# A change to a kernel

A Trainium2 kernel in Tile for eight cores. Each change is traced through the code before it is run; then its result is given, and at the end why.

## The inputs

From the reference program:

~~~python
kernel_name = 'mk_seq_postln_d1_jaxref_r8_c4c50a'
~~~

The reference program's inputs, by name, type and shape, before any split over the cores:

~~~text
L0_attn_x: bfloat16 [2, 1024, 256]
L0_attn_w_aq: bfloat16 [4, 4, 256, 128]
L0_attn_w_ak: bfloat16 [4, 256, 128]
L0_attn_w_av: bfloat16 [4, 256, 128]
L0_attn_w_ao: bfloat16 [4, 4, 128, 256]
L0_ffn_gate_w: bfloat16 [256, 64]
L0_ffn_bias: bfloat16 [64]
L0_ffn_w_gate: bfloat16 [64, 256, 96]
L0_ffn_w_up: bfloat16 [64, 256, 96]
L0_ffn_w_down: bfloat16 [64, 96, 256]
L0_ffn_ws_gate: bfloat16 [256, 96]
L0_ffn_ws_up: bfloat16 [256, 96]
L0_ffn_ws_down: bfloat16 [96, 256]
~~~

## The kernel

This version passes the check below.

~~~python
from contextlib import ExitStack
import numpy as np
import ml_dtypes
from concourse import mybir, bass
from concourse.kernels.custom_comms import mesh
F32 = mybir.dt.float32
F16 = mybir.dt.float16
BF = mybir.dt.bfloat16
A = mybir.AluOpType
AF = mybir.ActivationFunctionType
AX = mybir.AxisListType
G8 = [list(range(8))]
ET = mybir.EngineType
SCALE = float(128.0 ** -0.5)
def input_shard_spec():
    all3 = ("core_a", "core_b", "hbm")
    grp = ("core_b", "hbm")
    return {
        "L0_attn_x": ("core_a", None, None),
        "L0_attn_w_aq": (grp, None, None, None),
        "L0_attn_w_ak": (grp, None, None),
        "L0_attn_w_av": (grp, None, None),
        "L0_attn_w_ao": (grp, None, None, None),
        "L0_ffn_w_gate": (all3, None, None),
        "L0_ffn_w_up": (all3, None, None),
        "L0_ffn_w_down": (all3, None, None),
    }
def _bc(ap, d, n):
    shp = list(ap.shape)
    shp[d] = n
    return ap.broadcast_to(shp)
def _constants():
    bf = ml_dtypes.bfloat16
    pos = np.arange(1024, dtype=np.float32)[:, None]
    fr = np.power(np.float32(10000.0), -np.arange(64, dtype=np.float32) / np.float32(64))[None, :]
    ang = (pos * fr.astype(np.float32)).astype(np.float32)
    cos = np.cos(ang).astype(np.float32).T
    sin = np.sin(ang).astype(np.float32).T
    c = {}
    cs = np.stack([np.concatenate([cos, cos], 0), np.concatenate([-sin, sin], 0)], 1)
    c["cs0"] = np.ascontiguousarray(cs[:, :, 0:256]).reshape(128, 512)
    c["cs1"] = np.ascontiguousarray(cs[:, :, 256:512]).reshape(128, 512)
    c["cs2"] = np.ascontiguousarray(cs[:, :, 512:768]).reshape(128, 512)
    c["cs3"] = np.ascontiguousarray(cs[:, :, 768:1024]).reshape(128, 512)
    c["idf"] = np.eye(128, dtype=np.float32)
    c["idb"] = np.concatenate([np.eye(128), 0.25 * np.eye(128)], 1).astype(bf)
    k = np.arange(128)[:, None]
    m = np.arange(128)[None, :]
    c["tri"] = np.concatenate([k < m, k == m, np.ones((128, 128), bool)], 1).astype(np.float16)
    c["iota"] = np.tile(np.tile(np.arange(48) - 2047, 8)[None, :], (128, 1)).astype(np.float16)
    r = np.arange(8)
    p = np.arange(128)
    own = np.arange(2)[None, :, None] * 1024 + p[None, None, :] * 8 + r[:, None, None]
    c["own"] = np.tile(own.reshape(8, 1, 256), (1, 128, 1)).astype(np.float16)
    tid = np.arange(2)[None, None, :] * 1024 + p[:, None, None] * 8 + r[None, :, None]
    c["tid"] = tid.reshape(128, 16).astype(np.float16)
    sl = np.arange(3)[None, :] * 128 + p[:, None]
    c["sel8"] = (sl[:, :, None] // 48 == np.arange(8)).astype(np.float32).reshape(128, 24)
    return c
def _segments():
    out, j = [], 0
    for c in range(3):
        for e in range(8):
            a, b = max(e * 48, c * 128), min(e * 48 + 48, c * 128 + 128)
            if a < b:
                out.append((c, j, e, a - c * 128, b - a, a))
                j += 1
    return out
def _moe(tc, nc, sb, wk, outs, d):
    idh, hz = d["idh"], d["hz"]
    rr, gw, biasf, mhalf, idb, idf, tri, iota, tid, sel8, own = (d[k] for k in "rr gw biasf mhalf idb idf tri iota tid sel8 own".split())
    wsg, wsu, wsd, weg, weu, wed = (d[k] for k in "wsg wsu wsd weg weu wed".split())
    V, G, S, T = nc.vector, nc.gpsimd, nc.scalar, nc.tensor
    with tc.sbuf_pool(name="mo", bufs=1) as mo, tc.psum_pool(name="ps2", bufs=1) as ps, ExitStack() as es:
        es.enter_context(tc.manual_schedule(engines={ET.PE, ET.DVE, ET.Activation}))
        def psT(name, shape=(128, 512), dt=F32):
            return ps.tile(list(shape), dt, name=name, tag="T", bufs=2)
        def psG(name, shape=(128, 512), dt=F32):
            return ps.tile(list(shape), dt, name=name, tag="G", bufs=3)
        def psY(name, shape=(128, 512), dt=F32):
            return ps.tile(list(shape), dt, name=name, tag="Y", bufs=2)
        wps = ps.tile([128, 512], F32, name="wps")
        idr = idb
        def warm(n):
            for _ in range(n):
                T.matmul(wps[:], idr, wed_w, start=True, stop=True)
        wed_w = weg[:].rearrange("p e k f -> p (e k f)")[:, 0:512]
        z = sb.tile([128, 2, 256], F32, name="z")
        za = sb.tile([128, 2, 256], F32, name="za")
        zb = sb.tile([128, 256], F32, name="zb")
        V.tensor_tensor(out=za[:, 0, :], in0=rr[:, 0, :], in1=rr[:, 1, :], op=A.add)
        G.tensor_tensor(out=zb[:], in0=rr[:, 6, :], in1=rr[:, 7, :], op=A.add)
        V.tensor_tensor(out=za[:, 1, :], in0=rr[:, 4, :], in1=rr[:, 5, :], op=A.add)
        V.tensor_tensor(out=z[:, 0, :], in0=rr[:, 2, :], in1=rr[:, 3, :], op=A.add)
        V.tensor_tensor(out=z[:, 0, :], in0=z[:, 0, :], in1=za[:, 0, :], op=A.add)
        def stats(zt, b, tag):
            st = wk.tile([128, nc.vector.BN_STATS_DIM], F32, name="st")
            mv = sb.tile([128, nc.vector.BN_AGGR_DIM], F32, name="mv" + tag)
            ve = wk.tile([128, 1], F32, name="ve")
            rstd = sb.tile([128, 1], F32, name="rstd" + tag)
            V.bn_stats(out=st[:], in_=zt)
            V.bn_aggr(out=mv[:], in_=st[:])
            V.tensor_scalar(out=ve[:], in0=mv[:, 1:2], scalar1=1e-5, scalar2=None, op0=A.add)
            G.tensor_tensor(out=rstd[:], in0=ve[:], in1=mhalf[:, 0:1], op=A.pow)
            return mv, rstd
        zT = sb.tile([128, 2, 2, 128], F32, name="zT")
        mvs = [stats(z[:, 0, :], 0, "a0")]
        V.tensor_tensor(out=z[:, 1, :], in0=zb[:], in1=za[:, 1, :], op=A.add)
        mvs.append(stats(z[:, 1, :], 1, "a1"))
        for b in range(2):
            pt = psT("zt", (128, 256))
            for k in range(2):
                T.transpose(pt[:, k * 128:(k + 1) * 128], z[:, b, k * 128:(k + 1) * 128], idf[:])
            S.copy(out=zT[:, b, :, :].rearrange("p k t -> p (k t)"), in_=pt[:])
        lgs = []
        for b in range(2):
            lg = psY("lg")
            for k in range(2):
                T.matmul(lg[:, 0:64], zT[:, b, k, :], gw[:, k, :], start=(k == 0), stop=(k == 1))
            lgs.append(lg)
        warm(8)
        sc = sb.tile([128, 2, 64], F32, name="sc")
        for b in range(2):
            S.activation(out=sc[:, b, :], in_=lgs[b][:, 0:64], func=AF.Sigmoid, scale=mvs[b][1][:])
        sil = wk.tile([128, 1], F32, name="sil")
        S.activation(out=sil[:], in_=mhalf[:, 0:1], func=AF.Silu)
        x1h = sb.tile([128, 2, 256], F16, name="x1h")
        for b in range(2):
            V.tensor_scalar(out=x1h[:, b, :], in0=z[:, b, :], scalar1=mvs[b][0][:, 0:1], scalar2=mvs[b][1][:], op0=A.subtract, op1=A.mult)
        xaw = mo.tile([128, 8, 2, 265], F16, name="xaw")
        mesh.tile_mesh_allgather_device(tc, xaw[:, :, :, 0:256], x1h[:], "R p b m -> S p R b m", replica_groups=G8, stream="x")
        sbt = sb.tile([128, 2, 64], F32, name="sbt")
        V.tensor_tensor(out=sbt[:], in0=sc[:], in1=_bc(biasf[:].unsqueeze(1), 1, 2), op=A.add)
        g8 = sb.tile([128, 16, 8], F32, name="g8")
        sbg = sbt[:].rearrange("p b (g e) -> p (b g) e", g=8)
        for g in range(16):
            V.max(out=g8[:, g, :], in_=sbg[:, g, :])
        gs = sb.tile([128, 2, 8], F32, name="gs")
        V.tensor_tensor(out=gs[:].rearrange("p b g -> p (b g)").unsqueeze(2), in0=g8[:, :, 0:1], in1=g8[:, :, 1:2], op=A.add)
        gm = sb.tile([128, 2, 8], F32, name="gm")
        for b in range(2):
            V.max(out=gm[:, b, :], in_=gs[:, b, :])
        pen = sb.tile([128, 2, 8], F32, name="pen")
        V.tensor_tensor(out=pen[:], in0=gs[:], in1=_bc(gm[:, :, 3:4], 2, 8), op=A.is_lt)
        tmp = sb.tile([128, 2, 64], F32, name="tmp")
        V.scalar_tensor_tensor(out=tmp[:].rearrange("p b (g e) -> p (b g) e", g=8), in0=_bc(pen[:].rearrange("p b g -> p (b g)").unsqueeze(2), 2, 8), scalar=-1e30, in1=sbg, op0=A.mult, op1=A.add)
        tm = sb.tile([128, 2, 8], F32, name="tm")
        for b in range(2):
            V.max(out=tm[:, b, :], in_=tmp[:, b, :])
        sel = sb.tile([128, 8, 2, 8], F16, name="sel")
        V.tensor_tensor(out=sel[:].rearrange("p s b e -> p b s e"), in0=tmp[:].rearrange("p b (s e) -> p b s e", s=8), in1=_bc(_bc(tm[:, :, 5:6], 2, 8).unsqueeze(3), 3, 8), op=A.is_ge)
        sa = mo.tile([128, 8, 16], F16, name="sa")
        mesh.tile_mesh_alltoall_device(tc, sa[:], sel[:].rearrange("p s b e -> p s (b e)"), replica_groups=G8)
        wsl = sb.tile([128, 2, 64], F32, name="wsl")
        V.tensor_tensor(out=wsl[:].rearrange("p b (s e) -> p b s e", s=8), in0=sc[:].rearrange("p b (s e) -> p b s e", s=8), in1=sel[:].rearrange("p s b e -> p b s e"), op=A.mult)
        wsum = sb.tile([128, 2], F32, name="wsum")
        V.tensor_reduce(out=wsum[:].unsqueeze(2), in_=wsl[:], axis=AX.X, op=A.add)
        V.reciprocal(out=wsum[:], in_=wsum[:])
        wn = sb.tile([128, 8, 2, 8], F16, name="wn")
        for b in range(2):
            V.tensor_scalar(out=wn[:, :, b, :], in0=wsl[:, b, :].rearrange("p (s e) -> p s e", s=8), scalar1=wsum[:, b:b + 1], scalar2=2.5, op0=A.mult, op1=A.mult)
        wa = mo.tile([128, 8, 16], F16, name="wa")
        mesh.tile_mesh_alltoall_device(tc, wa[:], wn[:].rearrange("p s b e -> p s (b e)"), replica_groups=G8, stream="w")
        x1T = sb.tile([128, 2, 256], F16, name="x1T")
        pt = psG("x1t", (128, 2, 256), F16)
        for k in range(2):
            for b in range(2):
                T.transpose(pt[:, k, b * 128:(b + 1) * 128], x1h[:, b, k * 128:(k + 1) * 128], idh[:])
        S.copy(out=x1T[:], in_=pt[:])
        pg = psG("pg")
        pu = psG("pu")
        for k in range(2):
            T.matmul(pg[0:96, 0:256], wsg[:, k, :], x1T[:, k, :], start=(k == 0), stop=(k == 1))
        for k in range(2):
            T.matmul(pu[0:96, 0:256], wsu[:, k, :], x1T[:, k, :], start=(k == 0), stop=(k == 1))
        warm(8)
        gsh = sb.tile([96, 256], F32, name="gsh")
        hs = sb.tile([96, 256], BF, name="hs")
        S.activation(out=gsh[:], in_=pg[0:96, 0:256], func=AF.Silu)
        V.tensor_tensor(out=hs[:], in0=pu[0:96, 0:256], in1=gsh[:], op=A.mult)
        x1 = sb.tile([128, 2, 256], F32, name="x1")
        for b in range(2):
            V.tensor_scalar(out=x1[:, b, :], in0=z[:, b, :], scalar1=mvs[b][0][:, 0:1], scalar2=mvs[b][1][:], op0=A.subtract, op1=A.mult)
        L3, I1, ON = (tri[:, i * 128:(i + 1) * 128] for i in range(3))
        pp = psT("pp", (128, 8, 16))
        for k in range(8):
            T.matmul(pp[:, k:8, :], I1, sa[:, 0:8 - k, :], start=(k == 0), stop=False, skip_group_check=True)
        tot = sb.tile([128, 16], F16, name="tot")
        with nc.allow_low_precision("counts up to 8 are exact in fp16"):
            V.tensor_reduce(out=tot[:].unsqueeze(2), in_=sa[:].rearrange("p r f -> p f r"), axis=AX.X, op=A.add)
        T.matmul(pp[:], L3, _bc(tot[:].unsqueeze(1), 1, 8), start=False, stop=False, skip_group_check=True)
        T.matmul(pp[:, :, 8:16], ON, _bc(tot[:, 0:8].unsqueeze(1), 1, 8), start=False, stop=True, skip_group_check=True)
        posm = sb.tile([128, 128, 2], F16, name="posm")
        V.scalar_tensor_tensor(out=posm[:], in0=_bc(sa[:].rearrange("p r f -> p (r f)").unsqueeze(2), 2, 2), scalar=-2048.0, in1=_bc(pp[:].rearrange("p r f -> p (r f)").unsqueeze(2), 2, 2), op0=A.mult, op1=A.add)
        G.tensor_copy(out=xaw[:, :, :, 264:265].rearrange("p r b o -> p (r b) o"), in_=tid[:].unsqueeze(2))
        G.tensor_copy(out=xaw[:, :, :, 256:264], in_=wa[:].rearrange("p r (b e) -> p r b e", b=2))
        gp = [psG("gp%d" % c) for c in range(3)]
        iov = iota[:].rearrange("p (e s o) -> p e s o", e=8, o=2)
        for a in range(16):
            selm = mo.tile([128, 8, 24, 2], F16, name="selm", bufs=4)
            V.tensor_tensor(out=selm[:], in0=_bc(posm[:, a * 8:a * 8 + 8, :].unsqueeze(2), 2, 24), in1=iov, op=A.is_equal)
            sf = selm[:].rearrange("p e s o -> p (e s o)")
            for c in range(3):
                T.matmul(gp[c][:, 0:265], sf[:, c * 128:(c + 1) * 128], xaw[:, a // 2, a % 2, :], start=(a == 0), stop=(a == 15))
        xg = sb.tile([128, 3, 256], F16, name="xg")
        S.copy(out=xg[:, 0, :], in_=gp[0][:, 0:256])
        V.tensor_copy(xg[:, 1, :], gp[1][:, 0:256])
        S.copy(out=xg[:, 2, :], in_=gp[2][:, 0:256])
        tslot = sb.tile([128, 3], F16, name="tslot")
        wm = sb.tile([128, 3, 8], F32, name="wm")
        wslot = sb.tile([128, 3], F32, name="wslot")
        for c in range(3):
            V.tensor_copy(tslot[:, c:c + 1], gp[c][:, 264:265])
        ta = mo.tile([128, 8, 3], F16, name="ta")
        mesh.tile_mesh_allgather_device(tc, ta[:], tslot[:], "R p f -> S p R f", replica_groups=G8, stream="w")
        xgT = sb.tile([128, 2, 384], F16, name="xgT")
        for k in range(2):
            pt = psT("xgt", (128, 384), F16)
            for c in range(3):
                T.transpose(pt[:, c * 128:(c + 1) * 128], xg[:, c, k * 128:(k + 1) * 128], idh[:])
            if k == 0:
                V.tensor_copy(xgT[:, k, :], pt[:])
            else:
                S.copy(out=xgT[:, k, :], in_=pt[:])
        for c in range(3):
            V.tensor_tensor(out=wm[:, c, :], in0=gp[c][:, 256:264], in1=sel8[:, c * 8:c * 8 + 8], op=A.mult)
        V.tensor_reduce(out=wslot[:].unsqueeze(2), in_=wm[:], axis=AX.X, op=A.add)
        pg, pu = psY("peg"), psY("peu")
        for e in range(8):
            es_ = slice(e * 48, (e + 1) * 48)
            for w, p in ((weg, pg), (weu, pu)):
                for k in range(2):
                    T.matmul(p[0:96, es_], w[:, e, k, :], xgT[:, k, es_], start=(k == 0), stop=(k == 1))
        warm(3)
        ge = sb.tile([96, 384], F32, name="ge")
        S.activation(out=ge[:], in_=pg[0:96, 0:384], func=AF.Silu)
        for (c, j, e, col, w, s0) in _segments():
            V.tensor_tensor(out=hz[:, j, col:col + w], in0=pu[0:96, s0:s0 + w], in1=ge[:, s0:s0 + w], op=A.mult)
        do = sb.tile([128, 3, 256], BF, name="do")
        da = mo.tile([128, 3, 8, 256], BF, name="da")
        for c in range(3):
            pd = psG("pd")
            sg = [x for x in _segments() if x[0] == c]
            for i, (_, j, e, col, w, s0) in enumerate(sg):
                T.matmul(pd[:, 0:256], hz[:, j, :], wed[:, e, :], start=(i == 0), stop=(i == len(sg) - 1))
            S.activation(out=do[:, c, :], in_=pd[:, 0:256], func=AF.Copy, scale=wslot[:, c:c + 1])
            mesh.tile_mesh_allgather_device(tc, da[:, c], do[:, c, :], "R p f -> S p R f", replica_groups=G8, stream="d%d" % c)
        taf = sb.tile([128, 24], F32, name="taf")
        V.tensor_copy(taf[:], ta[:].rearrange("p r c -> p (r c)"))
        ct = mo.tile([128, 3, 8, 256], BF, name="ct")
        for c in range(3):
            for r in range(8):
                V.tensor_scalar(out=ct[:, c, r, :], in0=own[:], scalar1=taf[:, r * 3 + c:r * 3 + c + 1], scalar2=None, op0=A.is_equal)
        warm(6)
        yp = [psY("y0"), psY("y1")]
        for b in range(2):
            T.matmul(yp[b][:, 0:256], hs[:, b * 128:(b + 1) * 128], wsd[:], start=True, stop=False)
        z3 = sb.tile([128, 2, 256], F32, name="z3")
        fin = sb.tile([128, 2, 256], BF, name="fin")
        fa = mo.tile([128, 2, 8, 256], BF, name="fa")
        ov = outs[0].rearrange("b (p r) m -> b p (r m)", r=8)
        for c in range(3):
            for b in range(2):
                for r in range(8):
                    T.matmul(yp[b][:, 0:256], ct[:, c, r, b * 128:(b + 1) * 128], da[:, c, r, :], start=False, stop=(c == 2 and r == 7))
        for b in range(2):
            V.tensor_tensor(out=z3[:, b, :], in0=yp[b][:, 0:256], in1=x1[:, b, :], op=A.add)
            mv, rstd = stats(z3[:, b, :], b, "b%d" % b)
            V.tensor_scalar(out=fin[:, b, :], in0=z3[:, b, :], scalar1=mv[:, 0:1], scalar2=rstd[:], op0=A.subtract, op1=A.mult)
            mesh.tile_mesh_allgather_device(tc, fa[:, b], fin[:, b, :], "R p f -> S p R f", replica_groups=G8, stream="d%d" % b)
            fv = fa[:, b].rearrange("p r m -> p (r m)")
            nc.sync.dma_start(out=ov[b, 0:64], in_=fv[0:64])
            nc.scalar.dma_start(out=ov[b, 64:128], in_=fv[64:128])
def kernel(tc, ins, outs):
    nc = tc.nc
    cd = {k: nc.inline_tensor(v, name="kc_" + k) for k, v in _constants().items()}
    x_in = ins["L0_attn_x"]
    wq_in, wk_in, wv_in, wo_in = (ins["L0_attn_w_" + s] for s in ("aq", "ak", "av", "ao"))
    with tc.sbuf_pool(name="sb", bufs=1) as sb, tc.sbuf_pool(name="wk", bufs=2) as wk, ExitStack() as att:
        at = att.enter_context(tc.sbuf_pool(name="at", bufs=1))
        ps = att.enter_context(tc.psum_pool(name="ps", bufs=1))
        def const(name, dt, eng, pool=None):
            tl = (pool or sb).tile([128, cd[name].shape[1]], dt, name="c_" + name)
            eng.dma_start(out=tl[:], in_=cd[name][:, :])
            return tl
        xn = at.tile([128, 8, 256], BF, name="xn")
        xv = x_in.rearrange("b (t p) m -> p (b t) m", p=128)
        wk_s = at.tile([128, 2, 128], BF, name="wk_s")
        wkr_s = at.tile([128, 2, 128], BF, name="wkr_s")
        wv_s = at.tile([128, 2, 128], BF, name="wv_s")
        wq_s = at.tile([128, 4, 2, 128], BF, name="wq_s")
        wqr_s = at.tile([128, 4, 2, 128], BF, name="wqr_s")
        nc.sync.dma_start(out=xn[:, 0:4, :], in_=xv[:, 0:4, :])
        idb2 = const("idb", BF, nc.scalar)
        idb, idq = idb2[:, 0:128], idb2[:, 128:256]
        nc.scalar.dma_start(out=wq_s[:], in_=wq_in.rearrange("g h (k p) d -> p (g h) k d", p=128))
        nc.sync.dma_start(out=wk_s[:], in_=wk_in.rearrange("g (k p) d -> p (g k) d", p=128))
        cs = [const("cs0", F32, nc.sync, at)]
        nc.sync.dma_start(out=wv_s[:], in_=wv_in.rearrange("g (k p) d -> p (g k) d", p=128))
        cs.append(const("cs1", F32, nc.sync, at))
        nc.sync.dma_start(out=xn[:, 4:8, :], in_=xv[:, 4:8, :])
        cs.append(const("cs2", F32, nc.sync, at))
        cs.append(const("cs3", F32, nc.sync, at))
        idf = const("idf", F32, nc.sync)
        wo_s = at.tile([128, 4, 256], BF, name="wo_s")
        nc.sync.dma_start(out=wo_s[:], in_=wo_in.rearrange("g h d m -> d (g h) m"))
        gw_b = sb.tile([128, 2, 64], BF, name="gw_b")
        nc.sync.dma_start(out=gw_b[:], in_=ins["L0_ffn_gate_w"].rearrange("(k p) e -> p k e", p=128))
        bias_b = sb.tile([128, 64], BF, name="bias_b")
        nc.sync.dma_start(out=bias_b[:], in_=_bc(ins["L0_ffn_bias"][:].unsqueeze(0), 0, 128))
        tri = const("tri", F16, nc.sync)
        iota = const("iota", F16, nc.sync)
        tid = const("tid", F16, nc.sync)
        sel8 = const("sel8", F32, nc.sync)
        pid = nc.sync.partition_id()
        own = sb.tile([128, 256], F16, name="own")
        nc.sync.dma_start(out=own[:], in_=cd["own"][bass.ds(pid, 1), :, :].rearrange("r p f -> (r p) f"))
        wsg = sb.tile([128, 2, 96], BF, name="wsg")
        wsu = sb.tile([128, 2, 96], BF, name="wsu")
        wsd = sb.tile([96, 256], BF, name="wsd")
        nc.sync.dma_start(out=wsg[:], in_=ins["L0_ffn_ws_gate"].rearrange("(k p) f -> p k f", p=128))
        nc.sync.dma_start(out=wsu[:], in_=ins["L0_ffn_ws_up"].rearrange("(k p) f -> p k f", p=128))
        nc.sync.dma_start(out=wsd[:], in_=ins["L0_ffn_ws_down"][:, :])
        weg = sb.tile([128, 8, 2, 96], BF, name="weg")
        weu = sb.tile([128, 8, 2, 96], BF, name="weu")
        wed = sb.tile([96, 8, 256], BF, name="wed")
        nc.sync.dma_start(out=weg[:], in_=ins["L0_ffn_w_gate"].rearrange("e (k p) f -> p e k f", p=128))
        nc.sync.dma_start(out=weu[:], in_=ins["L0_ffn_w_up"].rearrange("e (k p) f -> p e k f", p=128))
        nc.sync.dma_start(out=wed[:], in_=ins["L0_ffn_w_down"].rearrange("e f m -> f e m"))
        gw = sb.tile([128, 2, 64], F32, name="gw")
        biasf = sb.tile([128, 64], F32, name="biasf")
        onem = sb.tile([128, 128], F32, name="onem")
        mhalf = sb.tile([128, 2], F32, name="mhalf")
        idh = sb.tile([128, 128], F16, name="idh")
        hz = sb.tile([96, 10, 128], BF, name="hz")
        rcs = sb.tile([128, 8, 4], F32, name="rcs")
        rs = sb.tile([128, 8, 256], F32, name="rs")
        rr = sb.tile([128, 8, 256], F32, name="rr")
        def psS(name, shape=(128, 512), dt=F32):
            return ps.tile(list(shape), dt, name=name, tag="S", bufs=4)
        def psT(name, shape=(128, 512), dt=F32):
            return ps.tile(list(shape), dt, name=name, tag="T", bufs=2)
        xT = at.tile([128, 2, 1024], BF, name="xT")
        xTp = at.tile([128, 2, 1024], BF, name="xTp")
        kh = at.tile([128, 8, 128], F16, name="kh")
        kl = at.tile([128, 8, 128], F16, name="kl")
        qh = at.tile([128, 8, 4, 128], F16, name="qh")
        ql = at.tile([128, 8, 4, 128], F16, name="ql")
        vv = at.tile([128, 8, 257], F16, name="vv")
        def u_const():
            nc.vector.memset(vv[:, :, 128:129], 1.0)
            nc.gpsimd.tensor_copy(out=wkr_s[:, :, 0:64], in_=wk_s[:, :, 64:128])
            nc.gpsimd.tensor_copy(out=wkr_s[:, :, 64:128], in_=wk_s[:, :, 0:64])
            for a, b in ((0, 64), (64, 0)):
                nc.gpsimd.tensor_copy(out=wqr_s[:, :, :, a:a + 64], in_=wq_s[:, :, :, b:b + 64])
        def u_xT(qt):
            pt = psS("xt", (128, 2, 256), BF)
            for k in range(2):
                for j in range(2):
                    nc.tensor.transpose(pt[:, k, j * 128:(j + 1) * 128], xn[:, qt * 2 + j, k * 128:(k + 1) * 128], idb)
            nc.vector.tensor_copy(xT[:, :, qt * 256:qt * 256 + 256], pt[:])
        def u_xTp(qt):
            sl = slice(qt * 256, qt * 256 + 256)
            for k in range(2):
                nc.gpsimd.tensor_copy(out=xTp[:, k, sl].rearrange("p (t r i) -> p t r i", r=8, i=16), in_=xT[:, k, sl].rearrange("p (t i r) -> p t r i", r=8, i=16))
        def rope(ws, wrs, qt, oh, ol, perm, shift):
            n = len(ws)
            sl = slice(qt * 256, qt * 256 + 256)
            cq = cs[qt][:].rearrange("p (a f) -> p a f", a=2)
            pa = psS("pa", (128, n, 256))
            for h in range(n):
                for k in range(2):
                    nc.tensor.matmul(pa[:, h, :], ws[h][:, k, :], xT[:, k, sl], start=(k == 0), stop=(k == 1))
            t1 = at.tile([128, n, 256], F32, name="t1", bufs=2)
            t2 = at.tile([128, n, 256], F32, name="t2", bufs=2)
            t3 = at.tile([128, n, 2, 128], F32, name="t3", bufs=2)
            def tab(a, p0=0, p1=128):
                t = _bc(cq[p0:p1, a:a + 1, :], 1, n) if n > 1 else cq[p0:p1, a:a + 1, :]
                return t if not perm else t.rearrange("p h (t i r) -> p h t i r", t=2, i=16)
            def src(ap):
                return ap if not perm else ap.rearrange("p h (t i r) -> p h t i r", t=2, i=16)
            def dst(ap):
                return ap if not perm else ap.rearrange("p h (t r i) -> p h t i r", t=2, i=16)
            if shift:
                nc.vector.tensor_tensor(out=dst(t1[:]), in0=src(pa[:]), in1=tab(0), op=A.mult)
                nc.vector.tensor_tensor(out=dst(t2[0:64]), in0=src(pa[64:128]), in1=tab(1, 0, 64), op=A.mult)
                nc.vector.tensor_tensor(out=dst(t2[64:128]), in0=src(pa[0:64]), in1=tab(1, 64, 128), op=A.mult)
            else:
                pb = psS("pb", (128, n, 256))
                for h in range(n):
                    for k in range(2):
                        nc.tensor.matmul(pb[:, h, :], wrs[h][:, k, :], xT[:, k, sl], start=(k == 0), stop=(k == 1))
                nc.vector.tensor_tensor(out=dst(t1[:]), in0=src(pa[:]), in1=tab(0), op=A.mult)
                nc.vector.tensor_tensor(out=dst(t2[:]), in0=src(pb[:]), in1=tab(1), op=A.mult)
            nc.gpsimd.tensor_tensor(out=t3[:].rearrange("p h t f -> p h (t f)"), in0=t1[:], in1=t2[:], op=A.add)
            t3v = t3[:].rearrange("p h t f -> p t h f")
            nc.scalar.copy(out=oh, in_=t3v)
            nc.vector.tensor_tensor(out=ol, in0=t3v, in1=oh, op=A.subtract)
        def u_k(qt, shift):
            ts = slice(qt * 2, qt * 2 + 2)
            rope([wk_s], [wkr_s], qt, kh[:, ts, :].unsqueeze(2), kl[:, ts, :].unsqueeze(2), False, shift)
        def u_q(qt, hp, shift):
            ts = slice(qt * 2, qt * 2 + 2)
            hs = slice(hp * 2, hp * 2 + 2)
            rope([wq_s[:, hp * 2 + i] for i in range(2)], [wqr_s[:, hp * 2 + i] for i in range(2)], qt, qh[:, ts, hs, :], ql[:, ts, hs, :], True, shift)
        def u_v(qt):
            pv = psS("pv", (128, 2, 128))
            for j in range(2):
                for k in range(2):
                    nc.tensor.matmul(pv[:, j, :], xT[:, k, (qt * 2 + j) * 128:(qt * 2 + j + 1) * 128], wv_s[:, k, :], start=(k == 0), stop=(k == 1))
            ts = slice(qt * 2, qt * 2 + 2)
            nc.scalar.copy(out=vv[:, ts, 0:128], in_=pv[:])
            nc.vector.tensor_tensor(out=vv[:, ts, 129:257], in0=pv[:], in1=vv[:, ts, 0:128], op=A.subtract)
        def quarter(qt, shift):
            return [lambda: u_xT(qt), lambda: u_k(qt, shift), lambda: u_q(qt, 0, shift), lambda: u_q(qt, 1, shift), lambda: u_v(qt), lambda: u_xTp(qt)]
        P = {}
        def u_S(t, kb):
            s = psS("s")
            qhf = qh[:, t, :, :].rearrange("p h q -> p (h q)")
            qlf = ql[:, t, :, :].rearrange("p h q -> p (h q)")
            nc.tensor.matmul(s[:], kh[:, kb, :], qhf, start=True, stop=False)
            nc.tensor.matmul(s[:], kh[:, kb, :], qlf, start=False, stop=False)
            nc.tensor.matmul(s[:], kl[:, kb, :], qhf, start=False, stop=True)
            p32 = at.tile([128, 512], F32, name="p32", bufs=3)
            phi = at.tile([128, 512], BF, name="phi", bufs=18)
            plo = at.tile([128, 512], BF, name="plo", bufs=18)
            nc.scalar.activation(out=phi[:], in_=s[:], func=AF.Exp, scale=SCALE)
            nc.scalar.activation(out=p32[:], in_=s[:], func=AF.Exp, scale=SCALE)
            if kb == t:
                for z in (phi, p32):
                    nc.gpsimd.affine_select(out=z[:], in_=z[:], compare_op=A.is_ge, fill=0.0, base=0, pattern=[[0, 4], [1, 8], [8, 16]], channel_multiplier=-1)
            nc.vector.tensor_tensor(out=plo[:], in0=p32[:], in1=phi[:], op=A.subtract)
            P[t, kb] = (phi, plo)
        O = {}
        def u_PV(t, h):
            hp, hh = h // 2, h % 2
            if hh == 0:
                O[t, hp] = ps.tile([128, 2, 256], F32, name="o", tag="O", bufs=2)
                O[t, hp, "n"] = wk.tile([128, 2, 128], F32, name="on")
            o, on = O[t, hp], O[t, hp, "n"]
            hsl = slice(h * 128, h * 128 + 128)
            for kb in range(t + 1):
                phi, plo = P[t, kb]
                nc.tensor.matmul(o[:, hh, 0:129], phi[:, hsl], vv[:, kb, 0:129], start=(kb == 0), stop=False)
                nc.tensor.matmul(o[:, hh, 0:128], phi[:, hsl], vv[:, kb, 129:257], start=False, stop=False, skip_group_check=True)
                nc.tensor.matmul(o[:, hh, 0:129], plo[:, hsl], vv[:, kb, 0:129], start=False, stop=(kb == t))
            if hh == 1:
                rc = rcs[:, t, hp * 2:hp * 2 + 2].unsqueeze(2)
                nc.vector.reciprocal(out=rc, in_=o[:, :, 128:129])
                nc.vector.tensor_tensor(out=on[:], in0=o[:, :, 0:128], in1=_bc(rc, 2, 128), op=A.mult)
        def u_oT(t, hp):
            ot = psT("ot", (128, 256))
            for h in range(2):
                nc.tensor.transpose(ot[:, h * 128:h * 128 + 128], O[t, hp, "n"][:, h, :], idf[:])
            oh = wk.tile([128, 256], F16, name="oh")
            ol = wk.tile([128, 256], F16, name="ol")
            nc.scalar.copy(out=oh[:], in_=ot[:])
            nc.vector.tensor_tensor(out=ol[:], in0=ot[:], in1=oh[:], op=A.subtract)
            O[t, hp, "T"] = (oh, ol)
        def u_proj(t, hp):
            oh, ol = O[t, hp, "T"]
            if hp == 0:
                O[t, "r"] = psT("rp", (128, 256))
            rp = O[t, "r"]
            for h in range(2):
                nc.tensor.matmul(rp[:], oh[:, h * 128:h * 128 + 128], wo_s[:, hp * 2 + h, :], start=(hp == 0 and h == 0), stop=False, skip_group_check=True)
            if hp == 0:
                for k in range(2):
                    nc.tensor.matmul(rp[:, k * 128:k * 128 + 128], xTp[:, k, t * 128:t * 128 + 128], idq, start=False, stop=False, skip_group_check=True)
            for h in range(2):
                nc.tensor.matmul(rp[:], ol[:, h * 128:h * 128 + 128], wo_s[:, hp * 2 + h, :], start=False, stop=(hp == 1 and h == 1), skip_group_check=True)
            if hp == 1:
                nc.scalar.copy(out=rs[:, t, :], in_=rp[:])
                mesh.tile_mesh_alltoall_device(tc, rr[t * 16:(t + 1) * 16, :, :], rs[:, t, :], "R (S a) c -> S a R c", replica_groups=G8)
        def u_gate():
            nc.gpsimd.memset(onem[:], 1.0 / 256.0)
            nc.gpsimd.memset(mhalf[:], -0.5)
            nc.gpsimd.tensor_scalar(out=hz[:], in0=wed[:, 0:5, :].rearrange("p e m -> p (e m)").rearrange("p (j c) -> p j c", j=10), scalar1=0.0, scalar2=None, op0=A.mult)
            nc.gpsimd.tensor_copy(out=idh[:], in_=idb)
            nc.gpsimd.tensor_copy(out=gw[:], in_=gw_b[:])
            nc.gpsimd.tensor_copy(out=biasf[:], in_=bias_b[:])
            gm = psT("gmean")
            for k in range(2):
                nc.tensor.matmul(gm[:, 0:64], onem[:], gw[:, k, :], start=(k == 0), stop=(k == 1))
            nc.vector.tensor_tensor(out=gw[:], in0=gw[:], in1=_bc(gm[:, 0:64].unsqueeze(1), 1, 2), op=A.subtract)
        def S_units(t):
            return [(lambda kb=kb: u_S(t, kb)) for kb in [t] + list(range(t))]
        def merge(*lists):
            items = [((i + 0.5) / len(a), n, f) for n, a in enumerate(lists) if a for i, f in enumerate(a)]
            return [f for _, _, f in sorted(items, key=lambda z: z[:2])]
        with tc.manual_schedule(engines={ET.PE}):
            u_const()
            q0, q1, q2, q3 = (quarter(i, i >= 2) for i in range(4))
            for u in q0 + merge(S_units(0) + S_units(1), q1):
                u()
            extra = {0: q2[0:2], 1: q2[2:4], 2: q2[4:], 3: q3[0:3], 4: q3[3:] + [u_gate]}
            pend = []
            for t in range(8):
                a = merge(S_units(t + 1) if 0 < t < 7 else [], extra.get(t, []))
                if t == 1:
                    a = a
                b = [(lambda h=h: u_PV(t, h)) for h in range(4)]
                seq = merge(b, a) if t else b + a
                nb = 0
                for f in seq:
                    f()
                    if f in b:
                        nb += 1
                        if nb == 1 and pend:
                            pend.pop(0)()
                        elif nb == 2 and pend:
                            pend.pop(0)()
                        elif nb == 3:
                            u_oT(t, 0)
                        elif nb == 4:
                            u_proj(t, 0)
                pend = [lambda t=t: u_oT(t, 1), lambda t=t: u_proj(t, 1)]
                if t == 7:
                    for f in pend:
                        f()
            sg = wk.tile([128, 1], F32, name="sg")
            nc.scalar.activation(out=sg[:], in_=mhalf[:, 0:1], func=AF.Sigmoid)
        att.close()
        _moe(tc, nc, sb, wk, outs, dict(rr=rr, idh=idh, hz=hz, rcs=rcs, gw=gw, biasf=biasf, mhalf=mhalf, idb=idb, idf=idf, tri=tri, iota=iota, tid=tid, sel8=sel8, own=own, wsg=wsg, wsu=wsu, wsd=wsd, weg=weg, weu=weu, wed=wed))
~~~

## The check

Each version is built for the chip and then run in the instruction-level simulator with its race detector on. The run must end, and the outputs must be finite and agree with the reference within bounds. A version can fail by a data race, a semaphore race, a deadlock, NaN or inf, wrong values, a read of memory that it has not written, or a refusal by the build. The simulator fills memory that was never written with NaN and refuses most reads of bytes that still belong to an earlier tile. Tile gives a tile its slot at its first write; tiles of one tag take their slots in the order in which the code first writes them, while other ready work may be reordered; a deadlock over slots is found when the kernel is built. The race detector takes semaphore waits and drains, with what follows from them, as order. Queue order serves between TensorE's matmuls and transposes, except in the row-tile case below; on another engine it does not order a compute instruction's write after an earlier compute instruction's read, whatever the distance. It also counts as data races, when nothing orders them, two engines on one PSUM bank and 32-partition quadrant, reads included; two matmuls from different row tiles of one tiling mode into one bank and quadrant; and two Pool instructions in which different Q7 cores both read or both write the same 16 partitions, the cores being counted from each operand's start partition. A wait on an engine's compute instruction covers its earlier compute instructions. Most reads of SBUF or PSUM bytes last written under another tensor's name are refused, padding included.

## Change 1, to the kernel above

~~~diff
--- before.py
+++ after.py
@@ -290,13 +290,15 @@
         wv_s = at.tile([128, 2, 128], BF, name="wv_s")
         wq_s = at.tile([128, 4, 2, 128], BF, name="wq_s")
         wqr_s = at.tile([128, 4, 2, 128], BF, name="wqr_s")
-        nc.sync.dma_start(out=xn[:, 0:4, :], in_=xv[:, 0:4, :])
+        pre = sb.tile([128, 1], F32, name="pre")
+        nc.sync.dma_start(out=xn[:, 0:2, :], in_=xv[:, 0:2, :])
         idb2 = const("idb", BF, nc.scalar)
         idb, idq = idb2[:, 0:128], idb2[:, 128:256]
-        nc.scalar.dma_start(out=wq_s[:], in_=wq_in.rearrange("g h (k p) d -> p (g h) k d", p=128))
-        nc.sync.dma_start(out=wk_s[:], in_=wk_in.rearrange("g (k p) d -> p (g k) d", p=128))
-        cs = [const("cs0", F32, nc.sync, at)]
-        nc.sync.dma_start(out=wv_s[:], in_=wv_in.rearrange("g (k p) d -> p (g k) d", p=128))
+        nc.sync.dma_start(out=wk_s[:], in_=wk_in.rearrange("g (p k) d -> p (g k) d", k=2))
+        cs = [const("cs0", F32, nc.scalar, at)]
+        nc.sync.dma_start(out=wq_s[:], in_=wq_in.rearrange("g h (p k) d -> p (g h) k d", k=2))
+        nc.sync.dma_start(out=wv_s[:], in_=wv_in.rearrange("g (p k) d -> p (g k) d", k=2))
+        nc.sync.dma_start(out=xn[:, 2:4, :], in_=xv[:, 2:4, :])
         cs.append(const("cs1", F32, nc.sync, at))
         nc.sync.dma_start(out=xn[:, 4:8, :], in_=xv[:, 4:8, :])
         cs.append(const("cs2", F32, nc.sync, at))
@@ -347,8 +349,17 @@
         qh = at.tile([128, 8, 4, 128], F16, name="qh")
         ql = at.tile([128, 8, 4, 128], F16, name="ql")
         vv = at.tile([128, 8, 257], F16, name="vv")
+        later = []
+        ROPE_LAG = [1]
+        def defer(n, f):
+            later.append([n, f])
         def u_const():
             nc.vector.memset(vv[:, :, 128:129], 1.0)
+            nc.vector.memset(pre[:], 0.0)
+            nc.scalar.activation(out=pre[:], in_=pre[:], func=AF.Exp)
+            for j in range(10):
+                nc.gpsimd.memset(hz[:, j, :], 0.0)
+            nc.gpsimd.memset(mhalf[:], -0.5)
             nc.gpsimd.tensor_copy(out=wkr_s[:, :, 0:64], in_=wk_s[:, :, 64:128])
             nc.gpsimd.tensor_copy(out=wkr_s[:, :, 64:128], in_=wk_s[:, :, 0:64])
             for a, b in ((0, 64), (64, 0)):
@@ -357,7 +368,7 @@
             pt = psS("xt", (128, 2, 256), BF)
             for k in range(2):
                 for j in range(2):
-                    nc.tensor.transpose(pt[:, k, j * 128:(j + 1) * 128], xn[:, qt * 2 + j, k * 128:(k + 1) * 128], idb)
+                    nc.tensor.transpose(pt[:, k, j * 128:(j + 1) * 128], xn[:, qt * 2 + j, :].rearrange("p (m k) -> p k m", k=2)[:, k, :], idb)
             nc.vector.tensor_copy(xT[:, :, qt * 256:qt * 256 + 256], pt[:])
         def u_xTp(qt):
             sl = slice(qt * 256, qt * 256 + 256)
@@ -394,8 +405,10 @@
                 nc.vector.tensor_tensor(out=dst(t2[:]), in0=src(pb[:]), in1=tab(1), op=A.mult)
             nc.gpsimd.tensor_tensor(out=t3[:].rearrange("p h t f -> p h (t f)"), in0=t1[:], in1=t2[:], op=A.add)
             t3v = t3[:].rearrange("p h t f -> p t h f")
-            nc.scalar.copy(out=oh, in_=t3v)
-            nc.vector.tensor_tensor(out=ol, in0=t3v, in1=oh, op=A.subtract)
+            def back():
+                nc.scalar.copy(out=oh, in_=t3v)
+                defer(1, lambda: nc.vector.tensor_tensor(out=ol, in0=t3v, in1=oh, op=A.subtract))
+            defer(ROPE_LAG[0], back)
         def u_k(qt, shift):
             ts = slice(qt * 2, qt * 2 + 2)
             rope([wk_s], [wkr_s], qt, kh[:, ts, :].unsqueeze(2), kl[:, ts, :].unsqueeze(2), False, shift)
@@ -410,7 +423,7 @@
                     nc.tensor.matmul(pv[:, j, :], xT[:, k, (qt * 2 + j) * 128:(qt * 2 + j + 1) * 128], wv_s[:, k, :], start=(k == 0), stop=(k == 1))
             ts = slice(qt * 2, qt * 2 + 2)
             nc.scalar.copy(out=vv[:, ts, 0:128], in_=pv[:])
-            nc.vector.tensor_tensor(out=vv[:, ts, 129:257], in0=pv[:], in1=vv[:, ts, 0:128], op=A.subtract)
+            defer(1, lambda: nc.vector.tensor_tensor(out=vv[:, ts, 129:257], in0=pv[:], in1=vv[:, ts, 0:128], op=A.subtract))
         def quarter(qt, shift):
             return [lambda: u_xT(qt), lambda: u_k(qt, shift), lambda: u_q(qt, 0, shift), lambda: u_q(qt, 1, shift), lambda: u_v(qt), lambda: u_xTp(qt)]
         P = {}
@@ -429,7 +442,7 @@
             if kb == t:
                 for z in (phi, p32):
                     nc.gpsimd.affine_select(out=z[:], in_=z[:], compare_op=A.is_ge, fill=0.0, base=0, pattern=[[0, 4], [1, 8], [8, 16]], channel_multiplier=-1)
-            nc.vector.tensor_tensor(out=plo[:], in0=p32[:], in1=phi[:], op=A.subtract)
+            defer(2 if kb == t else 1, lambda: nc.vector.tensor_tensor(out=plo[:], in0=p32[:], in1=phi[:], op=A.subtract))
             P[t, kb] = (phi, plo)
         O = {}
         def u_PV(t, h):
@@ -466,7 +479,7 @@
                 nc.tensor.matmul(rp[:], oh[:, h * 128:h * 128 + 128], wo_s[:, hp * 2 + h, :], start=(hp == 0 and h == 0), stop=False, skip_group_check=True)
             if hp == 0:
                 for k in range(2):
-                    nc.tensor.matmul(rp[:, k * 128:k * 128 + 128], xTp[:, k, t * 128:t * 128 + 128], idq, start=False, stop=False, skip_group_check=True)
+                    nc.tensor.matmul(rp[:].rearrange("p (m k) -> p k m", k=2)[:, k, :], xTp[:, k, t * 128:t * 128 + 128], idq, start=False, stop=False, skip_group_check=True)
             for h in range(2):
                 nc.tensor.matmul(rp[:], ol[:, h * 128:h * 128 + 128], wo_s[:, hp * 2 + h, :], start=False, stop=(hp == 1 and h == 1), skip_group_check=True)
             if hp == 1:
@@ -474,8 +487,6 @@
                 mesh.tile_mesh_alltoall_device(tc, rr[t * 16:(t + 1) * 16, :, :], rs[:, t, :], "R (S a) c -> S a R c", replica_groups=G8)
         def u_gate():
             nc.gpsimd.memset(onem[:], 1.0 / 256.0)
-            nc.gpsimd.memset(mhalf[:], -0.5)
-            nc.gpsimd.tensor_scalar(out=hz[:], in0=wed[:, 0:5, :].rearrange("p e m -> p (e m)").rearrange("p (j c) -> p j c", j=10), scalar1=0.0, scalar2=None, op0=A.mult)
             nc.gpsimd.tensor_copy(out=idh[:], in_=idb)
             nc.gpsimd.tensor_copy(out=gw[:], in_=gw_b[:])
             nc.gpsimd.tensor_copy(out=biasf[:], in_=bias_b[:])
@@ -488,22 +499,35 @@
         def merge(*lists):
             items = [((i + 0.5) / len(a), n, f) for n, a in enumerate(lists) if a for i, f in enumerate(a)]
             return [f for _, _, f in sorted(items, key=lambda z: z[:2])]
-        with tc.manual_schedule(engines={ET.PE}):
+        with tc.manual_schedule(engines={ET.PE, ET.DVE, ET.Activation}):
             u_const()
             q0, q1, q2, q3 = (quarter(i, i >= 2) for i in range(4))
+            def emit(f):
+                n = len(later)
+                old = later[:]
+                del later[:]
+                f()
+                new = later[:]
+                del later[:]
+                for d in old:
+                    d[0] -= 1
+                    if d[0] <= 0:
+                        d[1]()
+                    else:
+                        later.append(d)
+                later.extend(new)
             for u in q0 + merge(S_units(0) + S_units(1), q1):
-                u()
+                emit(u)
+            ROPE_LAG[0] = 2
             extra = {0: q2[0:2], 1: q2[2:4], 2: q2[4:], 3: q3[0:3], 4: q3[3:] + [u_gate]}
             pend = []
             for t in range(8):
                 a = merge(S_units(t + 1) if 0 < t < 7 else [], extra.get(t, []))
-                if t == 1:
-                    a = a
                 b = [(lambda h=h: u_PV(t, h)) for h in range(4)]
                 seq = merge(b, a) if t else b + a
                 nb = 0
                 for f in seq:
-                    f()
+                    emit(f)
                     if f in b:
                         nb += 1
                         if nb == 1 and pend:
@@ -516,9 +540,10 @@
                             u_proj(t, 0)
                 pend = [lambda t=t: u_oT(t, 1), lambda t=t: u_proj(t, 1)]
                 if t == 7:
+                    sg = wk.tile([128, 1], F32, name="sg")
+                    nc.scalar.activation(out=sg[:], in_=mhalf[:, 0:1], func=AF.Sigmoid)
                     for f in pend:
                         f()
-            sg = wk.tile([128, 1], F32, name="sg")
-            nc.scalar.activation(out=sg[:], in_=mhalf[:, 0:1], func=AF.Sigmoid)
+            assert not later
         att.close()
         _moe(tc, nc, sb, wk, outs, dict(rr=rr, idh=idh, hz=hz, rcs=rcs, gw=gw, biasf=biasf, mhalf=mhalf, idb=idb, idf=idf, tri=tri, iota=iota, tid=tid, sel8=sel8, own=own, wsg=wsg, wsu=wsu, wsd=wsd, weg=weg, weu=weu, wed=wed))
~~~

### Trace

1. Hunks in order.
 - Loads: adds `pre` [128,1] in `sb`; `xn` now arrives in three pieces; `wk_s`, `wq_s`, `wv_s` use `(p k)` row order; `cs0` moves to the scalar queue.
 - `u_const`: adds a `pre` memset and an Exp, ten `hz` memsets and the `mhalf` memset. It also adds the `later` list, `ROPE_LAG` and `defer`.
 - `u_xT`: transposes columns of stride 2.
 - `rope`: the `oh` copy and `ol` subtract are deferred (tag t3, two slots).
 - `u_v`: the low-part subtract is deferred (`pv` in tag S, four slots).
 - `u_S`: the `plo` subtract is deferred by 2 on the diagonal, else by 1 (tag plo, 18 slots).
 - `u_proj`: the residual matmul writes stride-2 columns of `rp`.
 - `u_gate`: loses the `mhalf` and `hz` writes.
 - Schedule: DVE and Activation join the manual order; units run through `emit`; the Sigmoid moves ahead of the last `pend`; `assert not later` is added.

2. Does the `(p k)` order stay consistent? The weights put row 2p+k at partition p, slice k. `rearrange("p (m k) -> p k m", k=2)[:, k, :]` makes xT[m,k,tok] = x[tok, 2m+k]. Contraction over (m,k) then matches for Q, K and V. The residual matmul sends xTp[m,k] to column 2m+k of `rp`, which is that element's true column. Its `start=False` falls on columns already written by the group's first matmul, `oh` against `wo_s` over all 256 columns. The Trainium skill's PSUM page says such a write accumulates where the bit is set, and a strided output touches only its addressed columns. Values agree.

3. Who writes the moved buffers? `hz` gets ten memsets of [96,128], which cover all ten slices. `mhalf` gets its memset in `u_const`, before the Sigmoid and `_moe`. `pre` is memset on DVE and then read and written by ACT under the same name; Tile tracks that dependency. In `u_xT(0)` tiles 0 and 1 come from `xn[:, 0:2, :]`; `u_xT(1)` uses 2 and 3 from the second load; quarters 2 and 3 use `xn[:, 4:8, :]`. All precede their reads.

4. How does `emit` order things? It takes `old = later[:]`, clears the list, calls `f()`, and only then decrements and fires the old entries. A `defer(1, …)` made in unit n therefore fires after the body of unit n+1, and `defer(2, …)` after the body of n+2. `back` fires inside that loop and its own `defer(1)` lands in `later`, for one unit further on.

5. First trips, numbered from 0: xT0 0, k0 1, q00 2, q01 3, v0 4, xTp0 5. `back` of q01 fires after 4 and its `ol` after 5; the `vv` low part of v0 fires after 5. The merge then gives xT1 6, S(0,0) 7, k1 8, q10 9, S(1,1) 10, q11 11, v1 12, S(1,0) 13, xTp1 14. S(0,0) at 7 finds `kh`, `kl`, `qh`, `ql` of tile 0 written. S(1,0)'s `plo` fires after 14. All precede PV(0,·) at 15 to 18, whose `plo` (0,0) fired after 9.

6. Can three ropes jam on t3's two slots? At k0, q00, q01 the Pool add of q01 waits for `ol` of k0. That subtract is queued on DVE after q01's two multiplies, which do not need the add, and the ACT copy it reads was issued after unit 2. No cycle. For `pv`, the unit before its subtract takes at most two S tiles, leaving room in four slots.

7. Middle trip, t=1: `a` is S(2,2), q20, S(2,0), q21, S(2,1), with keys .1, .3, .5, .7, .9 against PV keys .125, .375, .625, .875. The order is S(2,2) 21, PV 22, q20 23, PV 24, S(2,0) 25, PV 26, q21 27, PV 28, S(2,1) 29. With lag 2, q21's `back` fires after 29 and its `ol` after 30. S(4,·) at t=3 comes far later.

8. S(2,1) leaves `plo` pending at the end of t=1. What runs next? At t=2 `a` has six units, first key 1/12 = .083, below .125, so S(3,3) is unit 30 and the `plo` fires before PV(2,0) at 31. The same test for later t: len(a) is 8 at t=3, 10 at t=4, 7 at t=5, 8 at t=6. First keys are .0625, .05, .071, .0625, all below .125. Each time a unit other than a PV flushes the pending subtract.

9. Last trip: at t=6, `S_units(7)` is S(7,7), S(7,0) … S(7,6), keys up to 7.5/8 = .9375, above the last PV key .875. The final unit is therefore S(7,6). It is not diagonal, so its `plo` subtract sits in `later` with count 1. Nothing after the loop of t=6 flushes it; `pend` is merely reassigned.

10. At t=7, `S_units(t + 1) if 0 < t < 7 else []` gives nothing and `extra.get(7, [])` is empty, so `a` is empty and `seq` is the four PV units. The first emit runs PV(7,0)'s body first. Its loop `for kb in range(t + 1)` reaches kb=6 and issues `nc.tensor.matmul(o[:, hh, 0:129], plo[:, hsl], …)`. The only write to that `plo` tile is the pending subtract, issued when that body has returned. `phi` of (7,6) is written at once, so only `plo` is affected. `assert not later` does not catch this, because the entry is gone by the end.

11. What does the early read meet? The tile has no written byte and no slot at that point, since Tile assigns a slot at the first write. Dependencies follow access order in the code, so the subtract can only become a later write after the matmul; no wait can put it first. The read is of never-written tile memory. A build-time refusal or a slot cycle is another possible face of the same fault, but the printed lines do not show which check comes first.

12. Remaining places: the Sigmoid before `pend` reads `mhalf`, written long before. `own`, `iota` and `_moe` are untouched.

13. Weighing: layout, early deferrals, t3 and S slots all hold. The pending `plo` of (7,6) is certain on every schedule, since it is fixed by code order. The forecast is a read of memory not yet written, met at PV(7,0), kb=6.

Verdict before the run: it reads memory that it has not written, or goes out of bounds (chance of passing: 4 in 100).

### Result

The version read memory that it had not written, or went out of bounds.

~~~text
concourse.bass_interp.WorkerFailure: Worker process crashed during simulation: 1 (exit code 1), 2 (exit code 1), 3 (exit code 1), 4 (exit code 1), 5 (exit code 1), 6 (exit code 1), 8 (exit code 1)
Worker 1 raised RuntimeError: Attempt to read data for sbuf tensor plo_1416 (id: 232) accessed memory that's potentially conflicting with
- plo_947 (line 439, id: 166)
(The other workers' errors are in this exception's `raised`, and on stderr.)
~~~

## Trying a fix

Steps 9 and 10 found this. `plo_1416` is likely the tile of (7,6), whose deferred subtract is issued only after PV(7,0) has read it; with 18 slots, its bytes then still belong to `plo_947`. The repair must issue that subtract before PV(7,0).

~~~diff
--- before.py
+++ after.py
@@ -526,4 +526,6 @@
                 b = [(lambda h=h: u_PV(t, h)) for h in range(4)]
                 seq = merge(b, a) if t else b + a
+                if not a:
+                    emit(lambda: None)
                 nb = 0
                 for f in seq:
~~~

Only t=7 has an empty `a`. The one pending entry then has count 1, so one empty unit issues the (7,6) subtract before PV(7,0). Earlier trips start with an S unit and keep their order. No tile is added, and the 15 `plo` tiles of t=6 and t=7 together fit 18 slots. The remaining risk is a race or slot fault in the new DVE and Activation order that this crash hid. Chance of passing: 87 in 100.

The patched version passed the check.

The run confirms that the empty unit, by issuing (7,6)'s subtract before PV(7,0), cures the fault; the patched version was not run on a chip. It adds only that order and gives up no more than this subtract's one-unit delay; no further place needs mending. "Earlier trips start with an S unit" is false at t=0, where `seq = b + a` begins with PV(0,0). That is harmless: unit 14 had emptied `later`.

## Why change 1 failed

The deciding rule comes from the check: most reads of bytes that still belong to an earlier tile are refused, and a tile gets its slot only at its first write. Before the change, `u_S` issued the `plo` subtract in its own body, so no later unit could read the tile first. On a chip (not run) the code would be harmed too: the matmul is issued before its operand's only write, so it would multiply stale low parts.

The trace in hindsight. Steps 9 and 10 decided it. The unit order and the merge keys recount correctly.

Step 9, "Nothing after the loop of t=6 flushes it": too wide as worded, since the `emit` of PV(7,0) fires the entry, only after that body, as step 10 says. Step 11, "never-written tile memory": the tile itself was unwritten, but the message shows bytes of an earlier one.

The result settles step 11's open doubt: the build accepted the kernel and the simulator's read check met the fault. The step's "build-time refusal or a slot cycle" did not come about. The patched version's pass bears out step 13: layout, early deferrals, t3 and S slots hold.

To carry over. When a producer is deferred by a count of later units, list as many units after the last one of each loop trip as the count spans, especially where the filler list is empty, and check whether the countdown runs before or after the reads of each.
